# A change to a kernel

A Trainium2 kernel in raw Bass. Each change is traced through the code before it is run; then its result is given, and at the end why.

## The inputs

From the reference program:

~~~python
kernel_name = 'mk_xattn_ffn_d1_seqx_r2_1de055'
~~~

The reference program's inputs, by name, type and shape:

~~~text
x: float32 [2, 1024, 2048]
pos_BxS: int32 [2, 1024]
ctx_1024: float32 [2, 2048, 512]
L0_xattn_attn_read_w: float32 [512, 3, 4]
L0_xattn_attn_read_g: float32 [1536]
L0_xattn_attn_read_b: float32 [1536]
L0_xattn_qkv_w: float32 [3, 512, 512]
L0_xattn_attn_wod_w: float32 [520, 512]
L0_xattn_attn_wab_w: float32 [112, 512]
L0_xattn_attn_wab_b: float32 [112]
L0_xattn_attn_du_w: float32 [512, 8]
L0_xattn_attn_du_b: float32 [512]
L0_xattn_mlp_read_w: float32 [512, 2, 4]
L0_xattn_mlp_read_g: float32 [1024]
L0_xattn_mlp_read_b: float32 [1024]
L0_xattn_mlp_wod_w: float32 [520, 2048]
L0_xattn_mlp_wab_w: float32 [112, 2048]
L0_xattn_mlp_wab_b: float32 [112]
L0_xattn_mlp_du_w: float32 [512, 8]
L0_xattn_mlp_du_b: float32 [512]
L0_ffn_weight_q: int32 [2048, 2048]
L0_ffn_scale: float32 [2048, 32]
L0_ffn_zp: float32 [2048, 32]
L0_ffn_bias: float32 [2048]
~~~

## The kernel

This version passes the check below. Parts that the changes do not touch are left out, as marked.

~~~python
import math
from contextlib import ExitStack
import numpy as np
import concourse.bass as bass
from concourse import mybir
F32 = mybir.dt.float32
F32R = mybir.dt.float32r
I32 = mybir.dt.int32
BF16 = mybir.dt.bfloat16
ALU = mybir.AluOpType
ACT = mybir.ActivationFunctionType
AX = mybir.AxisListType.X
ds = bass.ds
P = 128
B, L, D = 2, 1024, 2048
# ... lines 16 to 20 left out
NH, HD = 16, 32
# ... lines 22 to 27 left out
TILES = T // P
KD, KH, KM = D // P, H // P, M // P
QT = L // P
HEADS = B * NH
# ... lines 32 to 36 left out
class Step:
    def __init__(self, reg, off, tiles):
        self.reg, self.off, self.tiles = reg, off, tiles
    def __sub__(self, n):
        return Step(self.reg, self.off - n, self.tiles)
    def exists(self):
        return self.reg is not None or self.off >= 0
    def at(self, per=1, extra=0):
        if self.reg is None:
            return per * self.off + extra
        return self.reg * per + (self.off * per + extra)
    def turn(self, ring, per, extra=0):
        if self.reg is None:
            return per * (self.off // ring) + extra
        return self.reg * (per // ring) + (self.off // ring * per + extra)
def steps(eng, tiles, depth, unroll, body, peel=0, start=0, after=None):
    head = -(-max(depth, peel) // unroll) * unroll
    turns = (tiles - head) // unroll
    for s in range(start, head):
        body(Step(None, s, tiles), s % unroll, lambda d, s=s: 0 <= s - d < tiles)
    if turns:
        with eng.Fori(0, turns) as i:
            base = i * unroll
            for j in range(unroll):
                body(Step(base, head + j, tiles), j, lambda d: True)
    for s in range(head + turns * unroll, tiles + depth):
        body(Step(None, s, tiles), s % unroll, lambda d, s=s: 0 <= s - d < tiles)
        if after is not None and s >= tiles:
            after(s - tiles)
def count(tile, per, event):
    if tile.reg is None and tile.off >= tile.tiles:
        return per * tile.tiles
    assert per * tile.off + event > 0
    return tile.at(per, event)
# ... lines 71 to 135 left out
def build_qkv(nc, io, k, zone):
    HD2 = HD // 2
    with ExitStack() as ctx:
# ... lines 139 to 153 left out
        psY, psA, psB, psC, psQ = banks(nc, "s1_", ("psY", [P, 2, 512]), ("psA", [P, KH, P]), ("psB", [P, KH, P]),
# ... lines 155 to 352 left out
        def scalar(act):
            def hi_y(s, o):
                act.wait_ge(yt_mm, count(s - 2, 3, o + 1))
                if (s - 3).exists():
                    act.wait_ge(qkv_mm, count(s - 3, 3, o + 1))
                act.activation(yth[:, o], y_bank[o][:], ACT.Copy).then_inc(yt_hi, 1)
# ... lines 359 to 492 left out
        def vector(dve, after):
            def lo_y(s, o):
                dve.wait_ge(yt_hi, count(s - 2, 3, o + 1))
                dve.tensor_tensor(ytl[:, o], y_bank[o][:], yth[:, o], ALU.subtract).then_inc(yt_lo, 1)
# ... lines 497 to 523 left out
            def body(s, p, live):
# ... lines 525 to 555 left out
                if live(2):
# ... lines 557 to 562 left out
                    dve.tensor_tensor(ra[:].rearrange("p (n j) -> p n j", j=HD2), src,
                                      spread(cos.unsqueeze(1), P, 2 * 2 * NH, HD2), ALU.mult).then_inc(rot_ab, 1)
                    swapped = psQ[:, 0:2].rearrange("p s (n x j) -> p (s n) x j", x=2, j=HD2)[:, :, ::-1, :]
                    dve.tensor_tensor(rb[:].rearrange("p (n x j) -> p n x j", x=2, j=HD2), swapped,
                                      spread(sin.rearrange("p (x j) -> p x j", x=2).unsqueeze(1),
                                             P, 2 * NH, 2, HD2), ALU.mult).then_inc(rot_ab, 1)
# ... lines 569 to 581 left out
        def projected(eng):
            eng.wait_ge(qkv_mm, 3 * TILES)
# ... lines 584 to 589 left out
        def added(eng, tiles):
            eng.wait_ge(rot, tiles)
        def values_made(act):
            act.wait_ge(v_ok, TILES)
        return dict(sync=sync, tensor=tensor, scalar=scalar, gpsimd=gpsimd, vector=vector, rows_read=rows_read, stored=stored,
                    state_stored=state_stored, projected=projected, reads_out=reads_out, banks_out=banks_out,
                    values_made=values_made, added=added)
def build_attention(nc, io, k, zone, qkv):
    with ExitStack() as ctx:
        _, _, sem = allocators(nc, ctx, "s2_")
        RING = 4
# ... lines 601 to 604 left out
        PK = len(packs)
# ... lines 606 to 627 left out
        SG = len(rows)
        blocks = [((0, 0), (0, 1)), ((1, 0), (1, 1)), ((0, 2), (1, 2)), ((0, 3), (1, 3), (1, 4)),
                  ((1, 5), (1, 6), (1, 7))]
        in_ = [sem(f"a_in{i}") for i in range(RING)]
        ones_ok = sem("a_ones")
        s_mm, mx_ok = sem("s_mm"), sem("mx_ok")
        mt_mm, mt_hi, mt_lo, m_in = sem("mt_mm"), sem("mt_hi"), sem("mt_lo"), sem("m_in")
        x_mm, exp_ok, pl_ok, pl4_ok = sem("x_mm"), sem("exp_ok"), sem("pl_ok"), sem("pl4_ok")
        vh_ok, vl_ok = sem("vh_ok"), sem("vl_ok")
        av_mm, o_ok = sem("av_mm"), sem("o_ok")
        o_out = [sem(f"o_out{i}") for i in range(2)]
        LAST = 4
        def load(sp, s, p):
            if (s - 4).exists():
                sp.wait_ge(x_mm, count(s - 4, PK, PK))
# ... lines 643 to 648 left out
        def sync_ahead(sp, i):
            if i == 1:
                qkv["rows_read"](sp)
                qkv["stored"](sp, TILES - 2)
                load(sp, Step(None, 0, HEADS), 0)
                load(sp, Step(None, 1, HEADS), 1)
        def sync(sp, after):
            def body(s, p, live):
                if s.reg is None and s.off == RING:
# ... lines 658 to 661 left out
                if live(2):
                    sp.wait_ge(mt_lo, count(s - 2, 1, 1))
                    sp.sem_inc(k["settled"], 1)
                    slot = (s.off - 2) % RING
# ... lines 666 to 668 left out
                if live(5):
                    sp.wait_ge(o_ok, count(s - 5, 2, 2))
# ... lines 671 to 674 left out
                          .then_inc(o_out[r], 16)
                    sp.dma_start(io["oS"][ds((s - 5).at(), 1), :], ot[2 * HD:VW, r, :]).then_inc(o_out[r], 16)
            steps(sp, HEADS, LAST + 1, RING, body, LAST + 2, start=2, after=after)
# ... lines 678 to 684 stand in the diff
                if due(s, QT, reduced[g - 1] if g else 0):
                    pe.wait_ge(mx_ok, count(s, QT, reduced[g - 1] if g else 0))
                masks = []
                for qi, off in rows[g]:
                    at, kk = off, 0
# ... lines 690 to 695 left out
                    if (qi, off) != rows[g][-1] and at % 512:
# ... lines 697 to 702 left out
            def turn_max(s, slot):
                pe.wait_ge(mx_ok, count(s - 1, QT, QT))
                pe.transpose(psX[slot % 2][0:QT, 512:512 + P], mx[:, (slot - 1) % 2], k["ident"][:]).then_inc(mt_mm, 1)
            def scoresT(s, slot, j):
# ... lines 707 to 711 left out
                elif due(s - 2, 2 * PK, 2 * (j - 1)):
                    pe.wait_ge(exp_ok, count(s - 2, 2 * PK, 2 * (j - 1)))
# ... lines 714 to 724 left out
                mm.then_inc(x_mm, 1)
            def values(s, r, g):
                if g == 0:
                    pe.wait_ge(vl_ok, count(s - 3, 1, 1))
                if g == 3:
                    pe.wait_ge(pl4_ok, count(s - 3, 1, 1))
                for half, ki in blocks[g]:
                    if half == 0:
                        pe.wait_ge(pl_ok, count(s - 3, PK - 1, ki + 1))
                    if ki == 0 and (s - 4).exists():
                        pe.wait_ge(o_ok, count(s - 4, 2, half + 1))
# ... lines 736 to 738 left out
                    for part in (ph, pl):
                        mm = pe.matmul(psO[0:VW, half, 512 - n:512], vs[:, r, ki, :], part[:, r, at:at + n],
                                       start=(ki == 0 and part is ph), stop=(ki == (3, 7)[half] and part is pl))
                    if ki == (3, 7)[half]:
                        mm.then_inc(av_mm, 1)
            qkv["reads_out"](pe)
            pe.wait_ge(ones_ok, 2)
            def body(s, slot, live):
                if s.reg is None and s.off == 1:
                    qkv["banks_out"](pe)
                for i in range(SG):
# ... lines 750 to 761 stand in the diff
                dve.wait_ge(mt_mm, count(s - 2, 1, 1))
            for qi, off in rows[g]:
                dve.tensor_reduce(mx[:, slot % 2, qi:qi + 1], psS[:, off:off + (qi + 1) * P], AX, ALU.max).then_inc(mx_ok, 1)
        def vector_ahead(dve, i):
# ... lines 766 to 772 stand in the diff
                    dve.wait_ge(o_out[r], dma_count(s - 2, 2, 3))
                dve.tensor_copy(ot[:, r, half * 512:(half + 1) * 512], psO[0:VW, half, :]).then_inc(o_ok, 1)
            def remainder(s, slot):
                dve.wait_ge(exp_ok, count(s - 2, 2 * PK, 2))
                if (s - 4).exists():
                    dve.wait_ge(av_mm, count(s - 4, 2, 2))
                dve.tensor_tensor(pl[:, slot % 2, 0:512], psX[slot % 2][:, 0:512], ph[:, slot % 2, 0:512], ALU.subtract)\
                   .then_inc(pl4_ok, 1)
            def body(s, slot, live):
                if live(0) and not (s.reg is None and s.off == 0):
# ... lines 783 to 788 stand in the diff
                    dve.wait_ge(mt_hi, count(s - 1, 1, 1))
                    if (s - 2).exists():
                        dve.wait_ge(m_in, dma_count(s - 2, 1, 2))
                    dve.scalar_tensor_tensor(mt[1][:].bitcast(F32R), psX[slot % 2][0:QT, 512:512 + P], -1.0, mt[0][:],
                                             ALU.mult, ALU.subtract).then_inc(mt_lo, 1)
                if live(2):
                    remainder(s, slot)
                if live(0) and not (s.reg is None and s.off == 0):
                    maxima(dve, s, slot, 2)
                    maxima(dve, s, slot, 3)
                if live(3):
                    evacuate(s - 3, (slot - 3) % 2, 0)
# ... lines 801 to 807 stand in the diff
                if j == 0 and (s - 4).exists():
                    act.wait_ge(av_mm, count(s - 4, 2, 2))
                src = psX[(slot + j) % 2][:, 0:wide[j]]
                at = base[packs[j][0]]
                if j and (s - 3).exists():
                    act.wait_ge(pl_ok, count(s - 3, PK - 1, j))
                full = pf[:, j - 1, 0:wide[j]] if j else src
                scale = float(1 / np.sqrt(np.float32(HD)))
                act.activation(ph[:, r, at:at + wide[j]], src, ACT.Exp, scale=scale).then_inc(exp_ok, 1)
                if j == 0:
                    act.wait_ge(exp_ok, count(s - 2, 2 * PK, 1))
                act.activation(full, src, ACT.Exp, scale=scale).then_inc(exp_ok, 1)
            def body(s, slot, live):
                if s.reg is None and s.off == 2:
                    qkv["values_made"](act)
                for j in range(PK):
                    if live(2):
                        exps(s, (slot - 2) % RING, j)
                    if j == 0 and live(1):
                        act.wait_ge(mt_mm, count(s - 1, 1, 1))
                        if (s - 2).exists():
                            act.wait_ge(m_in, dma_count(s - 2, 1, 2))
                        act.activation(mt[0][:].bitcast(F32R), psX[slot % 2][0:QT, 512:512 + P], ACT.Copy, scale=-1.0)\
                           .then_inc(mt_hi, 1)
# ... lines 832 to 838 stand in the diff
                qkv["added"](pool, TILES - 1)
                pool.memset(ka[K3:KM_, :, :].bitcast(F32), 1.0).then_inc(ones_ok, 1)
# ... lines 841 to 843 left out
        def gpsimd(pool):
            def body(s, slot, live):
# ... lines 846 to 848 left out
                pool.wait_ge(vh_ok, count(s - 2, 1, 1))
                v = k["v_flat"][:, ds((s - 2).at(QT * HD), QT * HD)].rearrange("p (t d) -> p t d", d=HD)
                pool.tensor_tensor(vs[:, r, :, HD:2 * HD], v, vs[:, r, :, 0:HD], ALU.subtract).then_inc(vl_ok, 1)
                for j in range(1, PK):
                    if j == 1 and (s - 4).exists():
                        pool.wait_ge(av_mm, count(s - 4, 2, 2))
                    pool.wait_ge(exp_ok, count(s - 2, 2 * PK, 2 * j + 2))
# ... lines 856 to 875 stand in the diff
    PA, PB = DR + NA + HW, HW + NA + RH
    A0, O0 = S0, S0 + NA
    B0 = O0 + H
    K0 = B0 + NA
    with ExitStack() as ctx:
# ... lines 881 to 888 left out
        pick = sb("w_pick", [NH, KH, P])
# ... lines 890 to 895 left out
        yraw = sb("w_y", [P, KH * P])
        yh = sb("w_yh", [P, KH, P], F32R)
        yl = sb("w_yl", [P, KH, P], F32R)
        sb = shelf(nc, "s3_", zone["S"], zone["S"] + 4 * zone["slot"] // 2)
        ypart = sb("w_yp", [P, 2, 2, KH * P])
        rr = sb("w_rr", [NH, B, L])
        sb = shelf(nc, "s3_", zone["small"] + zone["slot"] // 4 * 3, zone["keep"])
        sums = sb("w_sums", [P, B, HEADS // B * L // P])
# ... lines 904 to 925 left out
        psA, psB, psD, psX, psT0, psT1, psR = banks(
# ... lines 927 to 932 left out
        sums_in, rec_ok, rec_out, rr_in = sem("sums_in"), sem("rec_ok"), sem("rec_out"), sem("rr_in")
        w_hi, prep, w_lo, ready = sem("w_hi"), sem("prep"), sem("w_lo"), sem("ready")
        def prepare_sync(sp, i):
# ... lines 936 to 947 left out
        def prepare_scalar(act):
            act.wait_ge(prep, 2)
            act.activation(c64[:], flat64[:], ACT.Copy).then_inc(ready, 1)
            act.activation(pick[:].rearrange("h g (n d) -> h (g n) d", d=HD),
                           spread(k["ident"][0:NH, 0:NH].unsqueeze(2), NH, NH, HD), ACT.Copy).then_inc(ready, 1)
            for part, raw in enumerate((wraw0, wraw1)):
                act.wait_ge(w_in[part], 16)
                act.activation(wh[:, 2 * part:2 * part + 2], raw[:], ACT.Copy).then_inc(w_hi, 1)
            act.wait_ge(small_in, 64)
            act.activation(brow[:], braw[:], ACT.Copy).then_inc(w_hi, 1)
# ... lines 958 to 961 left out
        def prepare_gpsimd(pool):
            qkv["projected"](pool)
            pool.memset(one_c[:], 1.0).then_inc(ready, 1)
            pool.memset(eps_c[:], EPS).then_inc(ready, 1)
            pool.memset(pa[:, :, 0:1], 1.0).then_inc(ready, 1)
            pool.memset(spf[:, 0:HD], 0.0).then_inc(ready, 1)
# ... lines 968 to 970 left out
            pool.tensor_tensor(spf[:, HD:].rearrange("p (t j) -> p t j", j=HD),
                               spread(rw[:].rearrange("p t o -> p (t o)").unsqueeze(2), P, KD * 2, HD),
                               spread(m32[:].unsqueeze(1), P, KD * 2, HD), ALU.mult).then_inc(ready, 1)
            for part, raw in enumerate((wraw0, wraw1)):
                pool.wait_ge(w_hi, part + 1)
                pool.tensor_tensor(wl[:, 2 * part:2 * part + 2], raw[:], wh[:, 2 * part:2 * part + 2], ALU.subtract)\
                    .then_inc(w_lo, 1)
            pool.wait_ge(w_hi, 3)
            pool.sem_inc(k["settled"], 1)
            pool.wait_ge(w_lo, 2)
            pool.tensor_tensor(brow[64:P, :], braw[64:P, :], brow[64:P, :], ALU.subtract).then_inc(ready, 1)
            pool.wait_ge(ready, 8)
# ... lines 983 to 995 left out
        def load_inverse(sp, b):
            sp.wait_ge(rec_out, 16 * (b + 1))
            sp.dma_start(rr[:, b], io["oR"][b * NH:(b + 1) * NH]).then_inc(rr_in, 16)
        o_in = [sem(f"o_in{p}") for p in range(2)]
        o_ok, o_mm, o_norm, y_hi, y_lo = sem("o_ok"), sem("o_mm"), sem("o_norm"), sem("y_hi"), sem("y_lo")
        h_in = [sem(f"h_in{p}") for p in range(2)]
        ab_mm, pa_ok = sem("ab_mm"), sem("pa_ok")
# ... lines 1003 to 1014 left out
        def place(tile):
            n = tile.at()
            return n // QT, n % QT
# ... lines 1018 to 1025 left out
        LAST = 4
        def load_outputs(sp, s, p):
            if (s - 2).exists():
                sp.wait_ge(o_ok, count(s - 2, 1, 1))
            sp.sem_inc(k["settled"], 1)
            b_, kt_ = place(s)
            for half in range(2):
                src = io["oT"][half].rearrange("(g p) t -> p g t", p=P)
                sp.dma_start(ypart[:, p, half].rearrange("p (g j) -> p g j", j=P),
                             src[:, ds(b_ * KH, KH), ds(kt_ * P, P)]).then_inc(o_in[p], 16)
# ... lines 1036 to 1040 left out
                sp.wait_ge(res_ok, count(s - 3, C, SKIP))
            sp.sem_inc(k["settled"], 1)
            sp.dma_start(hin[:, q], io["hsD"][ds((s - 1).at(P), P), :]).then_inc(h_in[q], 16)
# ... lines 1044 to 1061 stand in the diff
                if s.reg is None and s.off == 2:
                    load_sums(sp, 1)
                if s.reg is None and s.off == 3:
                    store_inverse(sp, 1)
                if s.reg is None and s.off == 4:
                    load_inverse(sp, 1)
                if live(0):
                    load_outputs(sp, s, p)
# ... lines 1070 to 1077 left out
                    sp.sem_inc(k["settled"], 1)
                    sp.dma_start(io["giT"][ds((s - 5).at(), 1)].rearrange("o p f -> (o p) f"),
                                 gT[:, q].rearrange("p o f -> p (o f)")).then_inc(t_out[q], 16)
# ... lines 1081 to 1087 stand in the diff
                    if (s - 5).exists():
                        pe.wait_ge(g_ev, count(s - 5, 2, 1))
                elif j == 1:
# ... lines 1091 to 1102 left out
            def product(s, side, live):
                if side == 0:
                    pe.wait_ge(y_hi, count(s - 1, 1, 1))
                    pe.wait_ge(y_lo, count(s - 1, 1, 1))
                elif live(3):
                    pe.wait_ge(t_ev, count(s - 3, 4, 3))
                elif (s - 2).exists():
                    pe.wait_ge(pa_ok, count(s - 2, 2, 2))
                bank, cols = (psA, slice(0, PA)) if side == 0 else (psB, slice(PA, NW))
                n = cols.stop - cols.start
                pe.matmul(bank[:, 0:n], c64[:], brow[:, cols], start=True, stop=False)
                for kt in range(KH):
                    for a, b in ((yh, wh), (yh, wl), (yl, wh)):
                        mm = pe.matmul(bank[:, 0:n], a[:, kt], b[:, kt, cols], start=False,
                                       stop=(kt == KH - 1 and a is yl))
                mm.then_inc(ab_mm, 1)
            def spread_sums(s):
                if (s - 1).exists():
                    pe.wait_ge(pa_ok, count(s - 1, 2, 1))
                inv = rr[:].rearrange("h b t -> h (b t)")[:, ds(s.at(P), P)]
                for c in range(KH):
                    mm = pe.matmul(psA[:, c * P:(c + 1) * P], pick[:, c], inv, start=True, stop=True)
                mm.then_inc(o_mm, 1)
# ... lines 1126 to 1148 left out
            def read(s):
# ... lines 1150 to 1152 left out
                for half in range(2):
                    for i in reversed(range(8)):
                        kt = 8 * half + i
                        lead = HD if i else 0
                        mm = pe.matmul(psR[:, half, i * 2 * HD - lead:(i + 1) * 2 * HD], hT[:, kt],
# ... lines 1158 to 1167 stand in the diff
                    att["outputs_out"](pe)
                if s.reg is None and s.off == 5:
                    pe.wait_ge(rr_in, 32)
                if live(3):
# ... lines 1172 to 1182 stand in the diff
                if live(0):
                    spread_sums(s)
                if live(4):
                    turn_read(s, 0, live)
                    turn_read(s, 1, live)
                if live(1):
# ... lines 1189 to 1195 stand in the diff
            def bar(s, c):
                act.wait_ge(ab_ok, count(s - 2, 1, 1))
# ... lines 1198 to 1203 left out
            def evacuate(s, j):
# ... lines 1205 to 1208 left out
                act.activation(hT[:, 4 * j:4 * j + 4].rearrange("p t j -> p (t j)"), bank[:], ACT.Copy)\
                   .then_inc(t_ev, 1)
            def take(s, q, side):
                act.wait_ge(ab_mm, count(s - 1, 2, side + 1))
# ... lines 1213 to 1215 left out
                if side == 0:
                    act.activation(pa[:, q, 1:1 + PA], psA[:, 0:PA], ACT.Copy).then_inc(pa_ok, 1)
                else:
                    act.activation(pa[:, q, 1 + PA:], psB[:, 0:PB], ACT.Copy).then_inc(pa_ok, 1)
# ... lines 1220 to 1244 left out
            def gains_of_reads(s, p, o):
# ... lines 1246 to 1248 left out
                for c in range(KH):
                    i = o * KH + c
# ... lines 1251 to 1261 stand in the diff
                    bar(s, 0)
                if live(3):
# ... lines 1264 to 1272 left out
                if live(4):
                    spread_of_reads(s)
# ... lines 1275 to 1280 stand in the diff
                        act.wait_ge(d_mm, count(s - 2, 1, 1))
                    act.activation(dlT[:], psL, ACT.Copy).then_inc(dl_ok, 1)
                    take(s, q, 1)
# ... lines 1284 to 1295 stand in the diff
                pool.wait_ge(h_in[p], dma_count(s - 2, 2, 1))
                if (s - 3).exists():
                    pool.wait_ge(prod_ok, count(s - 3, C, FIRST + c))
                pool.tensor_tensor(t[:, c], plane(hin[:, p], c), g[:, p, c], ALU.subtract).then_inc(t_ok, 1)
            def gates(s, q):
# ... lines 1301 to 1309 left out
                pool.tensor_tensor(gate[:, 0], gate[:, 3], sp_[:, H:], ALU.add).then_inc(sg_ok, 1)
# ... lines 1311 to 1314 left out
                pool.tensor_scalar(gate[:, 1], gate[:, 0], 1e-5, None, ALU.add).then_inc(den_ok, 1)
            def gains(s, q):
# ... lines 1317 to 1320 left out
                pool.tensor_tensor(t[:, C - 1].rearrange("p (s r) -> p s r", r=RH), outs,
                                   spread(pa[:, q, K0:].unsqueeze(1), P, HS, RH), ALU.mult).then_inc(t_ok, 1)
# ... lines 1323 to 1325 left out
                pool.tensor_tensor(gate[:, 4], gate[:, 2], pa[:, q, B0:K0], ALU.mult).then_inc(gate_ok, 1)
# ... lines 1327 to 1330 left out
                pool.tensor_tensor(slots(g[:, q]), spread(outs.unsqueeze(1), P, C - 1, HS, RH),
                                   rows16(gate[:, 4], C - 1), ALU.mult).then_inc(g_ok, 1)
            def body(s, p, live):
# ... lines 1334 to 1337 left out
                if live(0):
                    pool.wait_ge(o_in[p], dma_count(s, 2, 2))
                    if (s - 1).exists():
                        pool.wait_ge(o_norm, count(s - 1, 1, 1))
                    pool.tensor_tensor(yraw[:], ypart[:, p, 0], ypart[:, p, 1], ALU.add).then_inc(o_ok, 1)
# ... lines 1343 to 1351 stand in the diff
                dve.wait_ge(r_mm, count(s - 4, 1, 1))
                if (s - 5).exists():
# ... lines 1354 to 1363 left out
            def normalise(s):
                view = psR[:].rearrange("p b (t o j) -> p b t o j", o=2, j=HD)
                dve.wait_ge(ln_e, count(s - 4, 2, 2))
                for o in range(2):
# ... lines 1368 to 1370 left out
                    dve.tensor_scalar(yn[:, o].rearrange("p (b t j) -> p b t j", b=2, j=HD), view[:, :, :, o],
                                      nmv[:, o, 0:1], nsc[:, 1, o:o + 1], ALU.subtract, ALU.mult).then_inc(yn_ok, 1)
            def update(s, p, c):
# ... lines 1374 to 1376 left out
                dve.tensor_tensor(bank[:], bank[:], t[:, c], ALU.mult).then_inc(prod_ok, 1)
                dve.wait_ge(prod_ok, count(s - 2, C, FIRST + c))
                dve.tensor_tensor(block_plane(res[:, p], c), bank[:].rearrange("p (t j) -> p t j", j=HD),
                                  g[:, p, c].rearrange("p (t j) -> p t j", j=HD), ALU.add).then_inc(res_ok, 1)
# ... lines 1381 to 1385 left out
            def deltas(s):
                dve.wait_ge(sp_e, count(s - 1, 3, 3))
                dve.scalar_tensor_tensor(psD[:], psD[:], 0.0, sp_[:, 0:H], ALU.max, ALU.add).then_inc(delta_ok, 1)
# ... lines 1389 to 1393 left out
                dve.tensor_tensor(slots(ab[:]), spread(delta.unsqueeze(1), P, C - 1, HS, RH),
                                  rows16(gate[:, 0], C - 1), ALU.mult).then_inc(ab_ok, 1)
            def skip(s, q):
                dve.wait_ge(ab_ok, count(s - 1, 1, 1))
                dve.wait_ge(t_ok, count(s - 1, C, SKIP))
                dve.tensor_tensor(psD[:], psD[:], t[:, C - 1], ALU.mult).then_inc(prod_ok, 1)
# ... lines 1400 to 1404 left out
                dve.tensor_tensor(block_plane(res[:, q], C - 1), psD[:].rearrange("p (t j) -> p t j", j=HD),
                                  plane(hin[:, q], C - 1).rearrange("p (t j) -> p t j", j=HD), ALU.add)\
                   .then_inc(res_ok, 1)
            def body(s, p, live):
# ... lines 1409 to 1413 left out
                if live(4):
                    normalise(s)
# ... lines 1416 to 1439 stand in the diff
    HW = H // 2
    S0 = DR + 1
# ... lines 1442 to 1445 left out
    with ExitStack() as ctx:
# ... lines 1447 to 1457 left out
        yraw = sb("w_y", [P, KM, P])
        yh = sb("w_yh", [P, 2, KM, P], F32R)
        yl = sb("w_yl", [P, 2, KM, P], F32R)
# ... lines 1461 to 1475 left out
        PT, RW = 2, 3
# ... lines 1477 to 1479 left out
        psAB, psA, psB, psT0, psT1 = banks(
# ... lines 1481 to 1484 left out
        small_in, w_hi, w_lo, prep, one_ok = (sem(n) for n in ("small_in", "w_hi", "w_lo", "prep", "one_ok"))
        y_in, y_hi, y_lo = sem("y_in"), sem("y_hi"), sem("y_lo")
        h_in = [sem(f"h_in{p}") for p in range(2)]
        xin_in = sem("xin_in")
        ab_mm, pa_ok = sem("ab_mm"), sem("pa_ok")
# ... lines 1490 to 1508 left out
        LAST = 5
        def sync_ahead(sp, i):
            if i == 0:
                sp.wait_ge(cleared, 1)
                sp.wait_ge(mlp["x_lo"], 2 * TILES)
                sp.wait_ge(mlp["w_lo"], KM)
            if i == RW - 1:
                sp.wait_ge(mlp["mm_u"], 7 * KS)
                sp.dma_start(braw[:], io["bsm2"]).then_inc(small_in, 16)
                sp.dma_start(du[:], io["du2"]).then_inc(small_in, 16)
            if i >= RW:
                sp.wait_ge(w_lo, i + 1 - RW)
            sp.dma_start(wraw[:, i % RW], io["wo2"][:, i * PT:(i + 1) * PT]).then_inc(w_in[i % RW], 16)
        def scalar_ahead(act, i):
            if i == 0:
                act.wait_ge(mlp["mm_u"], 7 * KS)
                act.wait_ge(stored["w_out"], 16 * stored["groups"])
            act.wait_ge(w_in[i % RW], 16 * (i // RW + 1))
            act.activation(wh[:, i * PT:(i + 1) * PT], wraw[:, i % RW], ACT.Copy).then_inc(w_hi, 1)
        def vector_ahead(dve, i):
            if i == 0:
                dve.wait_ge(mlp["mm_u"], 7 * KS)
                dve.wait_ge(stored["w_out"], 16 * stored["groups"])
            if i == RW:
# ... lines 1533 to 1540 left out
                dve.tensor_tensor(brow[64:P, :], braw[64:P, :], brow[64:P, :], ALU.subtract).then_inc(prep, 1)
            dve.wait_ge(w_hi, i + 1)
            part = slice(i * PT, (i + 1) * PT)
            dve.tensor_tensor(wl[:, part], wraw[:, i % RW], wh[:, part], ALU.subtract).then_inc(w_lo, 1)
        def load_y(sp, s):
            if (s - 1).exists():
                sp.wait_ge(y_lo, count(s - 1, 2, 2))
            else:
                sp.wait_ge(mlp["mm_u"], 7 * KS + 1)
# ... lines 1550 to 1552 left out
        def sync(sp, after):
            sp.wait_ge(mlp["mm_u"], CHUNKS * KM)
# ... lines 1555 to 1654 left out
        def hi_y(act, s, p, half):
            part = slice(half * KM // 2, (half + 1) * KM // 2)
            if half == 0:
                act.wait_ge(y_in, dma_count(s, 1, 1))
                if s.reg is None and s.off < 2:
                    act.wait_ge(mlp["mm_u"], 7 * KS + 3)
            if (s - 2).exists():
                act.wait_ge(ab_mm, count(s - 2, 2, 2))
            act.activation(yh[:, p, part], yraw[:, part], ACT.Copy).then_inc(y_hi, 1)
# ... lines 1664 to 1732 left out
        def gpsimd(pool, after):
            def lo_y(s, p, half):
                part = slice(half * KM // 2, (half + 1) * KM // 2)
                pool.wait_ge(y_hi, count(s, 2, half + 1))
                if s.reg is None and s.off < 2 and half == 0:
                    pool.wait_ge(mlp["mm_u"], 7 * KS + 5)
                pool.tensor_tensor(yl[:, p, part], yraw[:, part], yh[:, p, part], ALU.subtract).then_inc(y_lo, 1)
# ... lines 1740 to 1827 left out
        first = Step(None, 0, TILES)
        return dict(sync=sync, tensor=tensor, scalar=scalar, gpsimd=gpsimd, vector=vector, sync_ahead=sync_ahead,
                    scalar_ahead=scalar_ahead, vector_ahead=vector_ahead, load_y=lambda sp: load_y(sp, first),
                    hi_y=lambda act, half: hi_y(act, first, 0, half),
                    ab_mm=ab_mm, pa_ok=pa_ok, t_out=t_out, st_out=st_out, drained=drained)
def build_mlp(nc, io, k, zone, w1, plane):
    UNITS = CHUNKS * KM
    with ExitStack() as ctx:
# ... lines 1836 to 1853 left out
        w_hi, w_lo = sem("w_hi"), sem("w_lo")
# ... lines 1855 to 1857 left out
        ahead = {UNITS - 8: (0,), UNITS - 7: (1,), UNITS - 6: (2, 3), UNITS - 5: (4,), UNITS - 4: (5,), UNITS - 3: (6, 7)}
# ... lines 1859 to 1898 left out
        def sync_ahead(sp, i):
# ... lines 1900 to 1980 left out
        def tensor(pe):
            for u in range(1, UNITS):
                unit(pe, u)
        def scalar(act, hi_w2, hi_y):
            for u in range(UNITS):
                if u:
                    gate(act, u)
                if u + 3 < KS:
                    hi_w(act, u + 3)
                if u < UNITS - KS and 1 <= u % KS <= CH:
                    hi_x(act, CH * (u // KS + 1) + u % KS - 1)
                if 1 <= u - (CHUNKS - 1) * KS < KS:
                    hi_w(act, KS + u - 1 - (CHUNKS - 1) * KS)
                if u == CHUNKS * KS:
                    hi_w(act, KM - 1)
                for i in ahead.get(u, ()):
                    hi_w2(act, i)
                if u == UNITS - 2:
                    hi_y(act, 0)
                    hi_y(act, 1)
        def vector(dve, lo_w2):
            lo_w(dve, 2)
            for u in range(UNITS):
                dve.wait_ge(sil_ok, u + 1)
                dve.wait_ge(mm_u, u + 1)
                if u >= 2:
                    dve.wait_ge(mo_out[u % 2], 16 * (u // 2))
                dve.tensor_tensor(mo[:, u % 2], psU[u % 2][:], sil[:, u % 2], ALU.mult).then_inc(mo_ok, 1)
                if u + 3 < KS:
                    lo_w(dve, u + 3)
                if u < UNITS - KS and 1 <= u % KS <= CH:
                    lo_x(dve, CH * (u // KS + 1) + u % KS - 1)
                if 1 <= u - (CHUNKS - 1) * KS < KS:
                    lo_w(dve, KS + u - 1 - (CHUNKS - 1) * KS)
                if u == CHUNKS * KS:
                    lo_w(dve, KM - 1)
                if u - 3 in made:
                    plane["less_zero"](dve, made.index(u - 3))
                if u - 4 in made:
                    plane["times_scale"](dve, made.index(u - 4))
                for i in ahead.get(u, ()):
                    lo_w2(dve, i)
        return dict(sync=sync, tensor=tensor, scalar=scalar, vector=vector, sync_ahead=sync_ahead, tensor_ahead=tensor_ahead,
                    scalar_ahead=scalar_ahead, gpsimd_ahead=gpsimd_ahead, mm_u=mm_u, mo_ok=mo_ok, x_lo=x_lo, w_lo=w_lo)
# ... lines 2025 to 2058 left out
        return dict(load=load, less_zero=less_zero, times_scale=times_scale, store=store, w_out=w_out, groups=KH)
def build_ffn(nc, io, k, zone, w2):
    UNITS = C * TILES
# ... lines 2062 to 2064 left out
    with ExitStack() as ctx:
# ... lines 2066 to 2092 left out
        less_ok, w_ok, w_hi, w_lo = sem("less_ok"), sem("w_ok"), sem("w_hi"), sem("w_lo")
# ... lines 2094 to 2130 left out
        def sync_ahead(sp, i):
# ... lines 2132 to 2171 left out
        def hi_first(act, i):
            act.wait_ge(first_in[i], 16)
            part = slice(2 * i, 2 * i + 2)
            act.activation(wh0[:, part], wl0[:, part].bitcast(F32), ACT.Copy).then_inc(first_hi, 1)
        def lo_first(dve, i):
            part = slice(2 * i, 2 * i + 2)
# ... lines 2178 to 2214 left out
        def scalar(act):
            for u in range(3, UNITS):
                if u + 2 < UNITS:
                    hi_x(act, u + 2)
                for v in made_in(u):
                    hi_piece(act, v)
        def finish(dve, u):
            dve.wait_ge(mm_ok, u + 1)
            dve.wait_ge(b_ok, u + 1)
            dve.tensor_tensor(xb[:, u % 2], psF[u % 2][:], xb[:, u % 2], ALU.add).then_inc(y_ok, 1)
        def vector_ahead(dve, i):
# ... lines 2226 to 2233 left out
        def vector_amid(dve):
            finish(dve, 0)
            lo_x(dve, 2)
        def vector(dve):
            for u in range(3, UNITS):
                for v in made_in(u):
                    less_zero(dve, v)
                finish(dve, u)
                if u + 2 < UNITS:
                    lo_x(dve, u + 2)
                for v in made_in(u):
                    lo_piece(dve, v)
        def with_bias(pool, u):
            c = u // TILES
            pool.wait_ge(xb_in[u % 2], 16 * (u // 2 + 1))
            pool.tensor_tensor(xb[:, u % 2], xb[:, u % 2], fb[:, c * H:(c + 1) * H], ALU.add).then_inc(b_ok, 1)
# ... lines 2250 to 2259 left out
        def unit(pe, u):
# ... lines 2261 to 2266 left out
            if c and tile == 0:
                pe.wait_ge(w_lo, c * KD)
# ... lines 2269 to 2282 left out
        def tensor(pe):
            for u in range(4, UNITS):
                unit(pe, u)
        return dict(sync=sync, tensor=tensor, scalar=scalar, gpsimd=gpsimd, vector=vector, sync_ahead=sync_ahead,
                    tensor_ahead=tensor_ahead, scalar_ahead=scalar_ahead, vector_ahead=vector_ahead, gpsimd_ahead=gpsimd_ahead,
                    tensor_amid=tensor_amid, scalar_amid=scalar_amid, vector_amid=vector_amid)
def build_rest(nc, io, k, zone):
    held = len(TAKEN)
    qkv = build_qkv(nc, io, k, zone)
    att = build_attention(nc, io, k, zone, qkv)
    spent = TAKEN[held:]
    w1 = build_write1(nc, io, k, zone, qkv, att)
    plane = build_plane(nc, io, k, zone)
    mlp = build_mlp(nc, io, k, zone, w1, plane)
# ... lines 2297 to 2300 left out
    w2 = build_write2(nc, io, k, zone, mlp, plane, cleared)
    ffn = build_ffn(nc, io, k, zone, w2)
    renewed = TAKEN[held:]
    with nc.Block() as block:
        @block.sync
        def _(sp):
            def ahead(i):
                w1["prepare_sync"](sp, i)
                att["sync_ahead"](sp, i)
            qkv["sync"](sp, ahead)
            att["sync"](sp, lambda i: w1["sync_ahead"](sp, i))
            w1["sync"](sp, lambda i: mlp["sync_ahead"](sp, i))
            mlp["sync"](sp, w2["sync_ahead"], w2["load_y"])
            w2["sync"](sp, lambda i: ffn["sync_ahead"](sp, i))
            ffn["sync"](sp)
# ... lines 2316 to 2323 stand in the diff
        @block.scalar
# ... lines 2325 to 2331 stand in the diff
            ffn["scalar"](act)
        @block.gpsimd
        def _(pool):
            qkv["gpsimd"](pool, lambda i: att["gpsimd_ahead"](pool, i))
            qkv["added"](pool, TILES)
            w1["prepare_gpsimd"](pool)
            att["gpsimd"](pool)
            w1["gpsimd"](pool, lambda i: mlp["gpsimd_ahead"](pool, i))
            pool.wait_ge(mlp["mm_u"], KS)
# ... lines 2341 to 2346 left out
        def _(dve):
            def ahead(i):
                if i == 1:
# ... lines 2350 to 2356 stand in the diff
            ffn["vector"](dve)
def lay_out(nc):
# ... lines 2359 to 2371 left out
def build(nc, io):
    for name, shape in (("qkT", (2, 2, HEADS * HD, L)), ("hs2", (T, D)), ("giT", (TILES, P, 2 * H)),
                        ("mlpT", (TILES, P, M)), ("oT", (2, HEADS * HD, L)), ("oS", (HEADS, L)), ("oR", (HEADS, L)), ("hsD", (T, D)), ("wF", (P, KD * H)),
# ... lines 2375 to 2437 left out
~~~

## The check

Each version is built for the chip and then run in the instruction-level simulator with its race detector on. The run must end, and the outputs must be finite and agree with the reference within bounds. A version can fail by a data race, a semaphore race, a deadlock, NaN or inf, wrong values, a read of memory that it has not written, or a refusal by the build. The simulator fills memory that was never written with NaN and refuses most reads of bytes that still belong to an earlier tile.

## Change 1, to the kernel above

~~~diff
--- before.py
+++ after.py
@@ -678,7 +678,7 @@
         def stored(sp, heads):
             for r in range(2):
                 sp.wait_ge(o_out[r], 16 * 3 * heads // 2)
-        def tensor(pe):
+        def tensor(pe, amid, after):
             def scores(s, p, g):
                 if g == 0:
                     pe.wait_ge(in_[p], dma_count(s, RING, 6))
@@ -750,12 +750,14 @@
                     if live(0):
                         scores(s, slot, i)
                     if live(3):
+                        if s.reg is None and s.off == HEADS + 2 and i == SG - 2:
+                            amid()
                         values(s, (slot - 3) % 2, i)
                     if live(2):
                         scoresT(s, (slot - 2) % RING, i)
                     if i == 0 and live(1):
                         turn_max(s, slot)
-            steps(pe, HEADS, LAST, RING, body, LAST + 2)
+            steps(pe, HEADS, LAST, RING, body, LAST + 2, after=after)
         def maxima(dve, s, slot, g):
             dve.wait_ge(s_mm, count(s, SG, g + 1))
             if g == 0 and (s - 2).exists():
@@ -766,7 +768,7 @@
             if i == 1:
                 for g in range(SG - 1):
                     maxima(dve, Step(None, 0, HEADS), 0, g)
-        def vector(dve, after):
+        def vector(dve, amid, after):
             def evacuate(s, r, half):
                 dve.wait_ge(av_mm, count(s, 2, half + 1))
                 if half == 0 and (s - 2).exists():
@@ -783,6 +785,8 @@
                     maxima(dve, s, slot, 0)
                 if live(4):
                     evacuate(s - 4, slot % 2, 1)
+                    if s.reg is None and s.off == HEADS + 2:
+                        amid()
                 if live(0) and not (s.reg is None and s.off == 0):
                     maxima(dve, s, slot, 1)
                 if live(1):
@@ -801,7 +805,7 @@
                 if live(0):
                     maxima(dve, s, slot, 4)
             steps(dve, HEADS, LAST, RING, body, LAST + 2, after=after)
-        def scalar(act):
+        def scalar(act, after):
             def exps(s, slot, j):
                 r = slot % 2
                 act.wait_ge(x_mm, count(s - 2, PK, j + 1))
@@ -832,7 +836,7 @@
                     if j == 0 and live(2):
                         v = k["v_flat"][:, ds((s - 2).at(QT * HD), QT * HD)].rearrange("p (t d) -> p t d", d=HD)
                         act.activation(vs[:, slot % 2, :, 0:HD], v, ACT.Copy).then_inc(vh_ok, 1)
-            steps(act, HEADS, LAST, RING, body, LAST + 2)
+            steps(act, HEADS, LAST, RING, body, LAST + 2, after=after)
         def gpsimd_ahead(pool, i):
             if i == 0:
                 qkv["rows_read"](pool)
@@ -856,20 +860,23 @@
                     cols = slice(base[packs[j][0]], base[packs[j][0]] + wide[j])
                     pool.tensor_tensor(pl[:, r, cols], pf[:, j - 1], ph[:, r, cols], ALU.subtract).then_inc(pl_ok, 1)
             steps(pool, HEADS, LAST, RING, body, LAST + 2)
-        def values_read(sp):
-            sp.wait_ge(vh_ok, HEADS)
-            sp.wait_ge(vl_ok, HEADS)
-        def tables_read(sp):
-            sp.wait_ge(x_mm, PK * HEADS)
+        def values_read(sp, heads):
+            sp.wait_ge(vh_ok, heads)
+            sp.wait_ge(vl_ok, heads)
+        def tables_read(eng, heads):
+            eng.wait_ge(x_mm, PK * heads)
+        def maxima_out(pe):
+            pe.wait_ge(mx_ok, QT * HEADS)
         def scores_out(pe):
-            pe.wait_ge(mx_ok, QT * HEADS)
             pe.wait_ge(exp_ok, 2 * PK * HEADS)
             pe.wait_ge(pl4_ok, HEADS)
             pe.wait_ge(mt_lo, HEADS)
         def outputs_out(pe):
             pe.wait_ge(o_ok, 2 * HEADS)
+        def values_done(eng):
+            eng.wait_ge(av_mm, 2 * HEADS)
         return dict(sync_ahead=sync_ahead, sync=sync, vector_ahead=vector_ahead, tensor=tensor, scalar=scalar, gpsimd_ahead=gpsimd_ahead, gpsimd=gpsimd, vector=vector, stored=stored, values_read=values_read,
-                    tables_read=tables_read, scores_out=scores_out, outputs_out=outputs_out)
+                    tables_read=tables_read, maxima_out=maxima_out, scores_out=scores_out, outputs_out=outputs_out, values_done=values_done)
 def build_write1(nc, io, k, zone, qkv, att):
     HW = H // 2
     S0 = DR + 1
@@ -1044,18 +1051,21 @@
         def sync_ahead(sp, i):
             if i == 0:
                 load_sums(sp, 0)
+                att["values_read"](sp, NH)
+                load_outputs(sp, Step(None, 0, TILES), 0)
+                load_outputs(sp, Step(None, 1, TILES), 1)
             if i == 1:
                 store_inverse(sp, 0)
+                load_inverse(sp, 0)
             if i == 2:
-                att["values_read"](sp)
-                load_outputs(sp, Step(None, 0, TILES), 0)
-                load_inverse(sp, 0)
-                att["tables_read"](sp)
+                att["tables_read"](sp, HEADS)
                 load_state(sp, Step(None, 1, TILES), 0)
-                load_outputs(sp, Step(None, 1, TILES), 1)
         def vector_ahead(dve, i):
-            if i == 1:
+            if i == 0:
                 invert_sums(dve, 0)
+                att["tables_read"](dve, HEADS - 2)
+                dve.wait_ge(o_in[0], 32)
+                dve.tensor_tensor(yraw[:], ypart[:, 0, 0], ypart[:, 0, 1], ALU.add).then_inc(o_ok, 1)
         def sync(sp, after):
             def body(s, p, live):
                 q = 1 - p
@@ -1081,7 +1091,7 @@
             steps(sp, TILES, LAST + 1, 2, body, LAST + 2, start=2, after=after)
             for out in st_out + t_out:
                 sp.wait_ge(out, 16 * TILES // 2)
-        def tensor(pe, after):
+        def tensor(pe, part, after=None):
             def turn(s, q, j):
                 if j == 0:
                     pe.wait_ge(res_ok, count(s - 3, C, C))
@@ -1158,10 +1168,19 @@
                                        spf[:, HD + kt * 2 * HD - lead:HD + (kt + 1) * 2 * HD],
                                        start=True, stop=True)
                 mm.then_inc(r_mm, 1)
+            if part == 0:
+                att["maxima_out"](pe)
+                pe.wait_ge(w_lo, 2)
+                pe.wait_ge(ready, 8)
+                pe.wait_ge(rr_in, 16)
+                spread_sums(Step(None, 0, TILES))
+                return
+            if part == 1:
+                first = Step(None, 1, TILES)
+                product(first, 0, lambda d: d <= 1)
+                product(first, 1, lambda d: d <= 1)
+                return
             att["scores_out"](pe)
-            pe.wait_ge(w_lo, 2)
-            pe.wait_ge(ready, 8)
-            pe.wait_ge(rr_in, 16)
             def body(s, p, live):
                 q = 1 - p
                 if s.reg is None and s.off == 3:
@@ -1172,11 +1191,12 @@
                     turn(s, q, 0)
                     turn(s, q, 1)
                     turn(s, q, 2)
-                if live(1):
+                ahead = s.reg is None and s.off == 1
+                if live(1) and not ahead:
                     product(s, 0, live)
                 if live(3):
                     turn(s, q, 3)
-                if live(1):
+                if live(1) and not ahead:
                     product(s, 1, live)
                 if live(1):
                     turn_small(s, q, live)
@@ -1189,7 +1209,12 @@
                     deltas(s)
                 if live(3):
                     read(s)
-            steps(pe, TILES, LAST, 2, body, LAST + 2, after=after)
+            steps(pe, TILES, LAST, 2, body, LAST + 2, start=1, after=after)
+        def hi_y(act, s):
+            act.wait_ge(o_norm, count(s, 1, 1))
+            if (s - 1).exists():
+                act.wait_ge(ab_mm, count(s - 1, 2, 2))
+            act.activation(yh[:].rearrange("p t j -> p (t j)"), psA[:], ACT.Copy).then_inc(y_hi, 1)
         def scalar(act, after):
             act.add_instruction(mybir.InstLoadActFuncSet(
                 name=nc.get_next_instruction_name(), engine=mybir.EngineType.Activation, act_func_set_id=EXP_LN_SET))
@@ -1251,11 +1276,6 @@
                     made = act.activation(gT[:, p, o, c * P:(c + 1) * P], psT[o][:, c * P:(c + 1) * P], ACT.Identity,
                                           scale=gam[:, i:i + 1], bias=bet[:, i:i + 1])
                 made.then_inc(g_ev, 1)
-            def hi_y(s):
-                act.wait_ge(o_norm, count(s, 1, 1))
-                if (s - 1).exists():
-                    act.wait_ge(ab_mm, count(s - 1, 2, 2))
-                act.activation(yh[:].rearrange("p t j -> p (t j)"), psA[:], ACT.Copy).then_inc(y_hi, 1)
             def body(s, p, live):
                 q = 1 - p
                 if live(2):
@@ -1275,6 +1295,8 @@
                 if live(2):
                     bar(s, 2)
                 if live(1):
+                    if s.reg is None and s.off == 1:
+                        att["values_done"](act)
                     softplus_small(s, q)
                     act.wait_ge(dl_mm, count(s - 1, 1, 1))
                     if (s - 2).exists():
@@ -1284,12 +1306,12 @@
                 if live(4):
                     gains_of_reads(s, p, 0)
                 if live(0):
-                    hi_y(s)
+                    hi_y(act, s)
                 if live(1):
                     softplus(s)
                 if live(4):
                     gains_of_reads(s, p, 1)
-            steps(act, TILES, LAST, 2, body, LAST + 2, after=after)
+            steps(act, TILES, LAST, 2, body, LAST + 2, start=1, after=after)
         def gpsimd(pool, after):
             def rest(s, p, c):
                 pool.wait_ge(g_ok, count(s - 2, 1, 1))
@@ -1343,9 +1365,22 @@
                 if live(2):
                     rest(s, p, 2)
                 if live(1):
+                    if s.reg is None and s.off == 1:
+                        att["values_done"](pool)
                     gates(s, q)
                     gains(s, q)
-            steps(pool, TILES, LAST, 2, body, LAST + 2, after=after)
+            steps(pool, TILES, LAST, 2, body, LAST + 2, start=1, after=after)
+        def less_sums(dve, s):
+            dve.wait_ge(o_mm, count(s, 1, 1))
+            dve.wait_ge(o_ok, count(s, 1, 1))
+            dve.tensor_tensor(psA[:], psA[:], yraw[:], ALU.mult).then_inc(o_norm, 1)
+        def lo_y(dve, s):
+            dve.wait_ge(y_hi, count(s, 1, 1))
+            dve.tensor_tensor(yl[:].rearrange("p t j -> p (t j)"), psA[:], yh[:].rearrange("p t j -> p (t j)"),
+                              ALU.subtract).then_inc(y_lo, 1)
+        def vector_amid(dve):
+            less_sums(dve, Step(None, 0, TILES))
+            lo_y(dve, Step(None, 0, TILES))
         def vector(dve):
             att["outputs_out"](dve)
             def statistics(s):
@@ -1416,24 +1451,20 @@
                 if live(2):
                     update(s, p, 1)
                 if live(0):
-                    dve.wait_ge(o_mm, count(s, 1, 1))
-                    dve.wait_ge(o_ok, count(s, 1, 1))
-                    dve.tensor_tensor(psA[:], psA[:], yraw[:], ALU.mult).then_inc(o_norm, 1)
+                    less_sums(dve, s)
                 if live(2):
                     update(s, p, 2)
                 if live(1):
                     gates(s)
                 if live(0):
-                    dve.wait_ge(y_hi, count(s, 1, 1))
-                    dve.tensor_tensor(yl[:].rearrange("p t j -> p (t j)"), psA[:], yh[:].rearrange("p t j -> p (t j)"),
-                                      ALU.subtract).then_inc(y_lo, 1)
+                    lo_y(dve, s)
                 if live(1):
                     deltas(s)
                     skip(s, q)
                 if s.reg is None and s.off == 2:
                     invert_sums(dve, 1)
-            steps(dve, TILES, LAST, 2, body, LAST + 2)
-        return dict(sync_ahead=sync_ahead, vector_ahead=vector_ahead, prepare_sync=prepare_sync, prepare_scalar=prepare_scalar,
+            steps(dve, TILES, LAST, 2, body, LAST + 2, start=1)
+        return dict(sync_ahead=sync_ahead, vector_ahead=vector_ahead, vector_amid=vector_amid, hi_y=lambda act: hi_y(act, Step(None, 0, TILES)), prepare_sync=prepare_sync, prepare_scalar=prepare_scalar,
                     prepare_vector=prepare_vector, prepare_gpsimd=prepare_gpsimd, sync=sync, tensor=tensor, scalar=scalar, gpsimd=gpsimd, vector=vector, o_ok=o_ok, o_mm=o_mm,
                     r_mm=r_mm, g_mm=g_mm, g_ok=g_ok, t_ok=t_ok, res_ok=res_ok, t_ev=t_ev, t_out=t_out)
 def build_write2(nc, io, k, zone, mlp, stored, cleared):
@@ -2316,8 +2347,8 @@
         @block.tensor
         def _(pe):
             qkv["tensor"](pe)
-            att["tensor"](pe)
-            w1["tensor"](pe, lambda i: mlp["tensor_ahead"](pe, i))
+            att["tensor"](pe, lambda: w1["tensor"](pe, 1), lambda i: w1["tensor"](pe, 0) if i == 1 else None)
+            w1["tensor"](pe, 2, lambda i: mlp["tensor_ahead"](pe, i))
             mlp["tensor"](pe)
             w2["tensor"](pe, lambda i: ffn["tensor_ahead"](pe, i), lambda: ffn["tensor_amid"](pe))
             ffn["tensor"](pe)
@@ -2325,7 +2356,7 @@
         def _(act):
             qkv["scalar"](act)
             w1["prepare_scalar"](act)
-            att["scalar"](act)
+            att["scalar"](act, lambda i: w1["hi_y"](act) if i == 1 else None)
             w1["scalar"](act, lambda i: mlp["scalar_ahead"](act, i))
             mlp["scalar"](act, w2["scalar_ahead"], w2["hi_y"])
             w2["scalar"](act, lambda i: ffn["scalar_ahead"](act, i), lambda: ffn["scalar_amid"](act))
@@ -2350,7 +2381,7 @@
                     w1["prepare_vector"](dve)
                 att["vector_ahead"](dve, i)
             qkv["vector"](dve, ahead)
-            att["vector"](dve, lambda i: w1["vector_ahead"](dve, i))
+            att["vector"](dve, lambda: w1["vector_amid"](dve), lambda i: w1["vector_ahead"](dve, i))
             w1["vector"](dve)
             mlp["vector"](dve, w2["vector_ahead"])
             w2["vector"](dve, lambda i: ffn["vector_ahead"](dve, i), lambda: ffn["vector_amid"](dve))
~~~

### Trace

1. Hunks in order.
 - Attention `tensor`: `amid` at s.off == HEADS+2, i == SG-2, and `after`.
 - Attention `vector`: `amid` after `evacuate(s - 4, slot % 2, 1)`. `scalar` gains `after`.
 - `values_read`/`tables_read` take a head count. `scores_out` loses mx_ok to `maxima_out`. `values_done` is new (av_mm).
 - write1 sync: `values_read(NH)` and both `load_outputs` move to i=0, `load_inverse(0)` to i=1. DVE i=0 writes yraw and increments o_ok.
 - write1 `tensor` splits into parts 0 (psA), 1 (psA, psB) and 2. `hi_y` is hoisted.
 - ACT and Pool gain `values_done`. PE, ACT, Pool and DVE start at s=1.
 - `less_sums`, `lo_y`, `vector_amid` and the block wiring are added.

2. Trip numbers. HEADS=32, depth 4, peel 6, unroll 4: head=8, turns=6, tail s=32..35, with `after(0..3)` following each. The sync tail has depth 5, s=32..36. HEADS+2=34: `live(4)` is head 30 on DVE and `live(3)` is head 31 on PE, so both amid calls fire once. `blocks` has five groups and `maxima` runs to g=4, so SG=5 and the PE call sits before g=3.

3. Was the skipped s=0 carrying more than what moved? At s=0 the printed `live(0)` blocks are `spread_sums` (PE), `hi_y` (ACT), the yraw add (Pool), and `less_sums` plus `lo_y` (DVE). Each is issued once elsewhere for Step 0. `product` for s=1 is skipped by `ahead` and issued in part 1. Its `lambda d: d <= 1` makes `live(3)` false, and (s-2) does not exist, so side 1 has no other wait; the old s=1 call took the same branch. The totals o_mm, o_ok, o_norm, y_hi, y_lo and ab_mm are preserved.

4. Can DVE `after(0)` block forever? It needs sums_in, x_mm >= PK*30 and o_in[0] >= 32. PE issues scoresT of head 29 at s=31. SP at s=32 needs mt_lo >= 31, which DVE makes at s=31 (head 30), and o_ok for head 27, whose half 1 is evacuated at DVE s=31. SP then reaches `after(0)`, where `values_read(16)` is long met. DVE s=32 had waited on o_out for head 27, which SP stores in its s=32 body, ahead of the new loads. No cycle.

5. Does PE `after(1)` close a cycle? mx_ok >= 256 is complete after DVE s=31. rr_in >= 16 needs SP `after(1)`: mt_lo >= 32 (DVE s=32), o_ok of head 28 (half 1 at s=32), and rec_ok from DVE `after(0)`. None needs PE beyond s=33. The PE s=33 body needs pl4_ok of head 30 (DVE s=32) and o_ok of head 29 half 1, placed early in DVE s=33 before its remainder. It proceeds.

6. The amid pair. DVE s=34 first waits av_mm of head 30 half 1 (PE s=33), then `less_sums` waits o_mm >= 1 (PE `after(1)`) and o_ok >= 1. ACT `after(1)` waits o_norm >= 1 and gives y_hi. ACT stalls there with exps of head 31 already issued at s=33, so DVE's remainder and Pool's last pl_ok are supplied. DVE `lo_y` gives y_lo. PE s=34 g=0 and g=1 need o_ok of head 30: half 0 from DVE s=33, half 1 from the evacuation directly before DVE's amid. PE then does both products, and g=3 needs pl4_ok of head 31, issued at DVE s=33. Had DVE's amid preceded that evacuation the question would remain; it follows it. DVE's later wait for av_mm of head 31 comes after amid on both sides. The order is acyclic.

7. psA hazards. `spread_sums(0)` writes; DVE multiplies after o_mm; ACT reads after o_norm; DVE reads after y_hi; the side 0 product waits y_hi and y_lo; `spread_sums(1)` waits pa_ok >= 1. Every cross-engine pair on the bank has a semaphore, which the Trainium skill's PSUM page requires per bank and quadrant. Against attention's banks: `maxima_out` covers psS. psX readers are covered by `scores_out`, now in part 2. psS spans two banks, since qi=7 needs 1024 columns. psA and psB are one bank each, so they fit psS exactly if both lists start there. The attention bank list is left out; the printed lines agree with that reading and show no conflict.

8. Zone S. `values_read` drops from 32 heads to NH. v_flat uses QT*HD = 256 fp32 = 1 KiB per head. ypart is 2*2*512*4 = 8 KiB and rr is 2*1024*4 = 8 KiB, together 16 KiB, the span of heads 0..15 if v_flat starts at zone["S"]. vh_ok and vl_ok both at 16 cover the ACT and Pool reads. `load_inverse(0)` follows on the same SP queue after those waits. The v_flat base is left out, but the count fits exactly.

9. yraw, yh and yl. `tables_read(dve, 30)` frees ring slots 0 and 1 (heads 28 and 29). If yraw lay in slots 2 or 3, PE could still read it; the address line is left out, so this stays open. yh and yl are written after o_norm, hence after o_mm, which PE issued after every scoresT. The page on TensorE says matmuls complete in program order, so those two are safe wherever they lie among the tables.

10. o_ok now has two incrementers. DVE makes value 1; Pool makes value 2 only after o_norm >= 1, and that DVE instruction itself waited o_ok >= 1. The increments are ordered and SP's wait for 1 can be met only by the first. Pool's s=1 overwrite of yraw waits for the same o_norm.

11. Early ab_mm. It no longer implies attention's last matmul. ACT waits av_mm >= 64 before `softplus_small`, Pool before `gates`, DVE has `outputs_out`, and PE part 2 has `scores_out`. ACT's `take` writes pa, whose column 0 Pool memsets before attention, so pa lies outside attention's live space. `load_state` on SP still waits all x_mm; it loses the full values wait, which matters only if hin lay in the upper half of v_flat, and the two guards' names and targets point to the tables.

12. Operands. The new DVE add reads two SBUF tensors from partition 0 into SBUF. `hi_y` uses Copy, which the Trainium skill's ScalarE page lists among fillers in every set, so running before the EXP_LN load is harmless. psA to yh and yl is unchanged. w_lo >= 2, ready >= 8 and rr_in >= 16 in part 0 precede part 1 on PE, so c64, brow, wh, wl and pick are written before use. `load_outputs(1)` reads batch 0 of oT, as tile 0 does, behind `load_sums(0)`, whose body is left out.

13. Weighing. No deadlock was found through both amid points, and the counts are intact. The riskiest new access is DVE's yraw write during attention's tail, closed by `att["tables_read"](dve, HEADS - 2)` provided it lies in slots 0 or 1; next is psA/psB behind `maxima_out`. If the layout betrays either, a data race would be first. The forecast is a pass.

Verdict before the run: it passes the check (chance of passing: 77 in 100).

### Result

The version passed the check. It also gave the right result on a Trainium2 chip.

## Why change 1 passed

A near version failed with a data race:

~~~text
RaceCondition: Single-core race (core 0)
WRITE(s3_w_sp_166) without proper synchronization with prior op READ(s2_a_pl_129) which is PE instruction #3330, but this WRITE is only synchronized with PE instructions through #3313.
Prior Instruction I-4093 :  PE Matmult out=[dt.float32@s2_psO_set+512:[[1024, 65], [1, 512]]] in=[dt.float32r@s2_a_pl_129_set+8320:[[9216, 128], [1, 512]], dt.float32r@s2_a_vs_130_set+715:[[1040, 128], [1, 65]]] start_tensor_calc=False stop_tensor_calc=False tile_size=(128, 128) tile_position=(0, 0) 
[cut]
~~~

From that version to this one:

~~~diff
--- before.py
+++ after.py
@@ -874,6 +874,8 @@
         def outputs_out(pe):
             pe.wait_ge(o_ok, 2 * HEADS)
+        def values_done(eng):
+            eng.wait_ge(av_mm, 2 * HEADS)
         return dict(sync_ahead=sync_ahead, sync=sync, vector_ahead=vector_ahead, tensor=tensor, scalar=scalar, gpsimd_ahead=gpsimd_ahead, gpsimd=gpsimd, vector=vector, stored=stored, values_read=values_read,
-                    tables_read=tables_read, maxima_out=maxima_out, scores_out=scores_out, outputs_out=outputs_out)
+                    tables_read=tables_read, maxima_out=maxima_out, scores_out=scores_out, outputs_out=outputs_out, values_done=values_done)
 def build_write1(nc, io, k, zone, qkv, att):
     HW = H // 2
@@ -1294,4 +1296,6 @@
                     bar(s, 2)
                 if live(1):
+                    if s.reg is None and s.off == 1:
+                        att["values_done"](act)
                     softplus_small(s, q)
                     act.wait_ge(dl_mm, count(s - 1, 1, 1))
@@ -1362,4 +1366,6 @@
                     rest(s, p, 2)
                 if live(1):
+                    if s.reg is None and s.off == 1:
+                        att["values_done"](pool)
                     gates(s, q)
                     gains(s, q)
~~~

The easiest place to break it was attention's last head. `amid()` now issues both tile 0 products before `values` for g=3 of head 31, so `ab_mm` can reach 2 while PE still has matmuls reading `ph`, `pl` and `vs` to come. Anything in write1 that reuses those bytes and is ordered only by `ab_mm` is then unordered against them.

The near version shows this. A write of `s3_w_sp` was synchronised with PE only through #3313, while PE #3330, a matmul into the second half of `psO` that reads `s2_a_pl`, came later. The message is cut and does not name the writer. Likely it is ACT's `softplus_small`, and #3313 likely belongs to the products.

The lines that differ add `eng.wait_ge(av_mm, 2 * HEADS)`. That is 64, reached only by the half 1 increment of head 31, the last `values` matmul. ACT takes this wait before `softplus_small` and Pool before `gates`, each at `s.off == 1`. PE starts and completes matmuls in program order, as the Trainium skill's TensorE page says, so 64 covers every read of `pl`. The deciding rule comes from the message and the code: a semaphore covers only PE work issued up to its increment. Whether the Pool wait alone is needed was not run.

The trace in hindsight. Step 11 decided it: early `ab_mm` "no longer implies attention's last matmul", closed by av_mm >= 64 on ACT and Pool. Step 13 ranked the `yraw` write and psA/psB as riskiest, whereas the near run failed at the place step 11 had closed. Steps 7, 8 and 9 rested on left-out bank lists and addresses, and step 11's remark on `hin` on the names of guards. The pass settles for the simulator that these overlaps are ordered or absent, and that both amid points and the `after` calls do not deadlock; the chip gave the right result as well. It does not show which of them share bytes.

To carry over. When a later phase's matmuls are hoisted ahead of an earlier phase's last ones, check every consumer that used the hoisted semaphore as proof that the earlier phase was done, and look for a direct wait on that phase's final increment before each reuse of its buffers.
